# A change to a kernel

A Trainium2 kernel in raw Bass. Each change is traced through the code before it is run; then its result is given, and at the end why.

## The inputs

From the reference program:

~~~python
kernel_name = 'mk_seq_preln_d4_jaxref_r8_28ea6c'
~~~

The reference program's inputs, by name, type and shape:

~~~text
L0_attn_x: float32 [8, 256, 128]
L0_attn_Wq: float32 [128, 128]
L0_attn_Wv: float32 [128, 128]
L0_attn_Wo: float32 [128, 128]
L0_attn_Wg: float32 [128, 128]
L0_attn_beta: float32 [16]
L0_attn_ln_gamma: float32 [128]
L0_attn_ln_beta: float32 [128]
L0_ffn_Wg: float32 [128, 8]
L0_ffn_W1: float32 [8, 128, 512]
L0_ffn_b1: float32 [8, 512]
L0_ffn_W2: float32 [8, 512, 128]
L0_ffn_b2: float32 [8, 128]
L1_attn_wqk: float32 [128, 128]
L1_attn_bqk: float32 [128]
L1_attn_gamma: float32 [2, 128]
L1_attn_beta: float32 [2, 128]
L1_attn_wv: float32 [128, 128]
L1_attn_bv: float32 [128]
L1_attn_rel_bias: float32 [32]
L1_ffn_Wr: float32 [128, 8]
L1_ffn_br: float32 [8]
L1_ffn_W1: float32 [8, 128, 512]
L1_ffn_W2: float32 [8, 512, 128]
L2_attn_omega_raw: float32 [128]
L2_attn_B_weight: float32 [128, 128]
L2_ffn_w12: float32 [8, 256, 128]
L2_ffn_w3: float32 [8, 128, 128]
L2_ffn_shared_w1: float32 [512, 128]
L2_ffn_shared_w2: float32 [512, 128]
L2_ffn_shared_w3: float32 [128, 512]
L2_ffn_router_w: float32 [8, 128]
L2_ffn_expert_bias: float32 [8]
L3_attn_qkv_w: float32 [384, 128]
L3_attn_qkv_b: float32 [384]
L3_attn_proj_w: float32 [128, 128]
L3_attn_proj_b: float32 [128]
L3_ffn_W1: float32 [8, 128, 512]
L3_ffn_b1: float32 [8, 512]
L3_ffn_W2: float32 [8, 512, 128]
L3_ffn_b2: float32 [8, 128]
L3_ffn_Wr: float32 [128, 8]
L3_ffn_br: float32 [8]
~~~

## The kernel

This version passes the check below. Parts that the changes do not touch are left out, as marked.

~~~python
from contextlib import ExitStack
import math
import numpy as np
import concourse.bass as bass
from concourse import mybir
F32 = mybir.dt.float32
BF16 = mybir.dt.bfloat16
I32 = mybir.dt.int32
ALU = mybir.AluOpType
ACT = mybir.ActivationFunctionType
AX = mybir.AxisListType
P = 128
D = 128
NB, L = 8, 256
T = NB * L
NTILE = T // P
CH = 512
NCH = T // CH
TPC = CH // P
# ... lines 20 to 22 left out
EPS = 1e-5
# ... lines 24 to 58 left out
def build(nc, a, out):
# ... lines 60 to 63 left out
    def S(name):
        if name not in sems:
            sems[name] = ctx.enter_context(nc.semaphore(name))
        return sems[name]
    with ctx:
        x_sb = sb("x_sb", [P, NTILE, D])
        xn = sb("xn", [P, NTILE, D])
# ... lines 71 to 73 left out
        buf_c = sb("buf_c", [P, T])
        ident = sb("ident", [P, P])
        ones = sb("ones", [P, P])
        before = sb("before", [P, P])
        stats = sb("stats", [P, NTILE, 6])
        stats2 = sb("stats2", [P, NTILE, 6])
        lnt = sb("lnt", [P, 8, NTILE])
# ... lines 81 to 117 left out
        k_parts = [buf[:].bitcast(BF16)[:, T * z:T * (z + 1)] for buf, z in ((buf_b, 1), (buf_c, 0), (buf_c, 1))]
# ... lines 119 to 143 left out
        tile_seq = sb("tile_seq", [P, 2 * NTILE])
        past = sb("past", [P, 40])
        tile_no = sb("tile_no", [1, 44])
        rt = sb("rt", [P, 24, E * NTILE])
        rs = sb("rs", [P, 24, NTILE])
# ... lines 149 to 151 left out
        place_hot = buf_c[:].bitcast(BF16).rearrange("p (i s) -> p i s", s=P)
        tile_hot = xt[:].bitcast(BF16)[:, 0:3 * 2 * NTILE * 40].rearrange("p (z i j) -> p z i j", z=3, j=40)
# ... lines 154 to 168 left out
        y_rows = nc.dram_tensor("y_rows", [P + 2 * T + 4 * P, D], F32, kind="Internal").ap()
        def bank(n, lo=0, hi=CH):
            return psum[:, n, lo:hi]
        def tile_cols(i):
            return slice(i * P, (i + 1) * P)
        def chunk_cols(c):
            return slice(c * CH, (c + 1) * CH)
# ... lines 176 to 179 left out
        def over_e(ap):
            return ap.rearrange("p (o i) -> p o i", o=1).to_broadcast([P, E, NTILE])
        def over_i(ap):
            return ap.rearrange("p (e o) -> p e o", o=1).to_broadcast([P, E, NTILE])
        def x_rows(i):
            return x_sb[:, i, :]
        def x_chunk(c):
            return x_sb[:, TPC * c:TPC * (c + 1), :].rearrange("p i d -> p (i d)")
        x_flat = a["L0_attn_x"].rearrange("b l d -> (b l) d").rearrange("(i p) d -> p i d", p=P)
        out_flat = out.rearrange("b l d -> (b l) d").rearrange("(i p) d -> p i d", p=P)
        CONSTS = 12
        block = ctx.enter_context(nc.Block())
        class Chain:
            def __init__(self, eng, name):
                self.eng, self.sem, self.n = eng, S(name), 0
            def __call__(self, ins):
                ins.then_inc(self.sem, 1)
                self.n += 1
            def wait(self):
                self.eng.wait_ge(self.sem, self.n)
# ... lines 200 to 214 stand in the diff
            7: dict(k=1, w1=w1_a, w2=w2_a, bias=True, act=ACT.Relu, r=3),
        }
        moe_cfg[1].update(order=1, t0=0, k0=0)
        moe_cfg[3].update(order=2, t0=moe_tiles(2), k0=2)
        moe_cfg[7].update(order=3, t0=moe_tiles(2) + moe_tiles(1), k0=3)
        def sp_moe(sp, n):
            k, k0, nt, t0 = moe_cfg[n]["k"], moe_cfg[n]["k0"], moe_tiles(moe_cfg[n]["k"]), moe_cfg[n]["t0"]
            for c in range(NCH):
                sp.wait_ge(S("xn"), NTILE * n + TPC * (c + 1))
                sp.dma_start(x_rows_dram[P + c * CH:P + (c + 1) * CH, :].rearrange("(i p) d -> p i d", p=P),
                             xn[:, TPC * c:TPC * (c + 1), :]).then_inc(S("x_out"), 16)
            for u in range(4):
                sp.wait_ge(S(f"y_out{u}"), (t0 + nt) * 4)
            for c in range(NCH):
                for kk in range(k):
                    dst = (buf_a, buf_b)[kk][:, chunk_cols(c)].rearrange("p (i d) -> p i d", d=D)
                    src = y_rows[P + kk * T + c * CH:P + kk * T + (c + 1) * CH, :].rearrange("(i p) d -> p i d", p=P)
                    sp.dma_start(dst, src).then_inc(S(f"back{c}"), 16)
# ... lines 233 to 257 left out
        def _(sp):
            for c in range(NCH):
                sp.dma_start(x_sb[:, TPC * c:TPC * (c + 1), :], x_flat[:, TPC * c:TPC * (c + 1), :])\
# ... lines 261 to 288 left out
            sp.dma_start(w_b2[:], a["L2_attn_B_weightT"]).then_inc(S("w4_in"), 16)
            sp.dma_start(om[:, 0:1], a["L2_attn_omega_raw"].rearrange("(p o) -> p o", o=1)).then_inc(S("w4_in"), 16)
# ... lines 291 to 302 left out
            if STAGES > 1:
                sp_moe(sp, 1)
                for dst, src in ((w1_a[:], a["L3_ffn_W1"].rearrange("e p f -> p e f")),
# ... lines 306 to 309 left out
                    sp.dma_start(dst, src).then_inc(S("w_moe7_in"), 16)
            if STAGES > 3:
                sp_moe(sp, 3)
            if STAGES > 6:
                sp.wait_ge(S("offsets"), 1)
                for dst, src in ((w_qkv, a["L3_attn_qkv_wT"]), (b_qk[:], a["L3_attn_qkv_bT"]), (pair_turn[:], a["const_pair"]),
# ... lines 316 to 319 left out
                    sp.dma_start(dst, src).then_inc(S("w6_in"), 16)
# ... lines 321 to 358 left out
        def _(gp):
# ... lines 360 to 370 left out
            for dst, pattern, base, step in ((thr[:], [[P, 40]], 0, 0), (col_no[:], [[1, P]], 0, 0), (row_no[:], [[0, 1]], 0, 1),
                                             (tile_seq[:], [[1, 2 * NTILE]], 1, 0), (past[:], [[0, 10], [P, 4]], P + 2 * T, 1)):
                gp.iota(dst, pattern, base=base, channel_multiplier=step, allow_small_or_imprecise_dtypes=True)\
                    .then_inc(S("consts"), 1)
            gp.iota(tile_no[:], [[1, 44]], base=-1, channel_multiplier=0, allow_small_or_imprecise_dtypes=True)\
                .then_inc(S("consts"), 1)
            gp.dma_start(lam_col[:, 0:1], a["L0_attn_beta"].rearrange("(h o) -> h o", o=1).to_broadcast([RH, D // RH]))\
                .then_inc(S("lam_in"), 16)
            if STAGES > 1:
                pool_moe(gp, 1)
            if STAGES > 3:
                pool_moe(gp, 3)
            if STAGES > 6:
# ... lines 384 to 392 stand in the diff
        def act_block0(act):
            act_norm(act, 0)
            def silu(c):
                act.wait_ge(S("g_ps"), c + 1)
                act.activation(buf_a[:, chunk_cols(c)], bank(4), ACT.Silu).then_inc(S("gate"), 1)
            def ret_rows(c):
                act.wait_ge(S("ret_ps"), c + 1)
                act.activation(buf_c[:, chunk_cols(c)], bank(5), ACT.Copy).then_inc(S("ret_rows"), 1)
            act_xt(act, 0, 0)
            for c in range(NCH):
                if c + 1 < NCH:
                    act_xt(act, 0, c + 1)
# ... lines 405 to 408 left out
            act_norm(act, 0, "r")
# ... lines 410 to 413 left out
        def act_moe(act, n):
            cfg = moe_cfg[n]
            nt, t0 = moe_tiles(cfg["k"]), cfg["t0"]
            act_norm(act, n)
            for c in range(NCH):
                act_xt(act, n, c)
            if n == 1:
                act.wait_ge(S("gap1"), 1)
                act.activation(rs[:, 11, :], rs[:, 10, :], ACT.Exp).then_inc(S("gap_exp1"), 1)
            if n == 3:
                act.wait_ge(S("logits3"), 1)
                act.activation(rt[:, 0, :], rt[:, 7, :], ACT.Sigmoid).then_inc(S("scores3"), 1)
            used, order = NTILE * cfg["k"], cfg["order"]
# ... lines 427 to 432 stand in the diff
                    act.wait_ge(S("moe_h_ps"), j + (t0 - 1))
                act.activation(xst[:, u, :], bank(u, 0, P), ACT.Copy).then_inc(S("moe_xst"), 1)
            def hidden(j, u):
                act.wait_ge(S("moe_ht_ps"), j + (t0 + 1))
                if not (isinstance(j, int) and j < 2):
                    act.wait_ge(S("moe_y_ps"), j + (t0 - 1))
                act.activation(hidt[:, u, :], bank(4 + u), cfg["act"]).then_inc(S("moe_ht"), 1)
            rows(0, 0)
            rows(1, 1)
            def steps(g, last=False):
                for u in range(4):
                    j = g * 4 + u
                    if not (last and u >= 2):
                        rows(j + 2, u % 2)
                    hidden(j, u % 2)
            steps(0)
            with act.Fori(1, nt // 4 - 1) as g:
                steps(g)
            steps(nt // 4 - 1, last=True)
# ... lines 452 to 465 stand in the diff
                act.wait_ge(S("qk_ps2"), c + 1)
                act.activation(hid[:, c % 2, :], bank(2 + c % 2), ACT.Silu, bias=cols1[:, 0:1]).then_inc(S("qk2"), 1)
            def values(c):
# ... lines 469 to 474 stand in the diff
                qk(c)
                if c >= 1:
                    values(c - 1)
            values(NCH - 1)
            for b in range(NB):
                if b >= 2:
# ... lines 481 to 494 stand in the diff
                if c == 0:
                    act.wait_ge(S("pads4"), 2)
                act.wait_ge(S("force_ps4"), c + 1)
                act.activation(wave_a[:, 2 * c:2 * c + 2, P:], bank(2 + c % 2).rearrange("p (b t) -> p b t", t=L),
                               ACT.Copy, scale=float(np.float32(DT) ** 2)).then_inc(S("force4"), 1)
        def act_offsets(act):
            act.wait_ge(S("w_moe7_in"), 16 * 5)
            for e in range(E):
                if e >= 2:
                    act.wait_ge(S("idle_ps"), e - 1)
                for k in range(KF):
                    last = act.activation(idle[:, (e % 2) * KF + k, :], ones[:], ACT.Relu, scale=b1_cols[:, k, e:e + 1])
                last.then_inc(S("idle"), 1)
        def act_proj6(act):
            for c in range(NCH):
# ... lines 510 to 517 stand in the diff
                .then_inc(S("scores5"), 1)
            def chunk(c):
                for m in range(UNITS):
                    n, u = UNITS * c + m, m % 2
                    if not (isinstance(c, int) and n < 2):
                        act.wait_ge(S("h5"), n - 1)
                    act.wait_ge(S("up5"), n + 1)
                    act.activation(hid[:, u, :], bank(u), ACT.Silu).then_inc(S("silu5"), 1)
            chunk(0)
# ... lines 527 to 534 stand in the diff
                for src, part, ready, done in ((hid, 0, "f6", "p0_6"), (hidt, 1, "r6", "p1_6")):
                    for z, parts in enumerate((q_parts, k_parts)):
                        act.wait_ge(S(ready), 2 * c + z + 1)
                        act.activation(parts[part][:, chunk_cols(c)], src[:, z, :], ACT.Copy).then_inc(S(done), 1)
            def steps(g, first=False):
                for i in range(2 * HEADS):
                    n = g * (2 * HEADS) + i
                    act.wait_ge(S("low6"), n + 1)
                    if not (first and i < 4):
                        act.wait_ge(S("t6"), n - 3)
                    for t in range(2):
                        last = act.activation(probs(i)[:, t * L:(t + 1) * L], bank(i % 4, t * L, (t + 1) * L), ACT.Exp,
                                              scale=-1.0, bias=low[:, i % 4, t:t + 1])
                    last.then_inc(S("exp6"), 1)
                    if (i - 1) % 8 in BY_ACT:
                        act.wait_ge(S("t6"), n)
                        if not (first and i < 3):
# ... lines 552 to 554 left out
                    if i % 8 == 1 and not (first and i == 1):
# ... lines 556 to 562 left out
            steps(0, first=True)
# ... lines 564 to 567 left out
        def _(act):
# ... lines 569 to 577 left out
            if STAGES > 4:
                act_block4(act)
# ... lines 580 to 588 left out
        def pe_xt(pe, n, c):
            pe.wait_ge(S("xn"), NTILE * n + TPC * (c + 1))
            if c >= 2:
                pe.wait_ge(S("xt"), NCH * n + c - 1)
            for j in range(TPC):
                last = pe.transpose(bank(c % 2, j * P, (j + 1) * P), xn[:, TPC * c + j, :], ident[:])
            last.then_inc(S("xt_ps"), 1)
        def pe_block0(pe):
            pe.wait_ge(S("w0_in"), 16 * 6)
            def project(c):
                pe.wait_ge(S("xt"), NCH * 0 + c + 1)
                for w, b, used, done in ((w_v, 3, "state", "v_ps"), (w_q, 2, "ret", "q_ps"), (w_g, 4, "gate", "g_ps")):
                    if c >= 1:
                        pe.wait_ge(S(used), 2 * c if used == "state" else c)
                    pe.matmul(bank(b), w[:], xt[:, chunk_cols(c)], start=True, stop=True).then_inc(S(done), 1)
            def turn(c):
# ... lines 605 to 607 left out
                for j in range(TPC):
                    last = pe.transpose(bank(5, j * P, (j + 1) * P), buf_b[:, tile_cols(TPC * c + j)], ident[:])
                last.then_inc(S("ret_ps"), 1)
            pe_xt(pe, 0, 0)
            for c in range(NCH):
                if c + 1 < NCH:
                    pe_xt(pe, 0, c + 1)
# ... lines 615 to 618 left out
            def turn_back(c):
                pe.wait_ge(S("rn_rows"), TPC * (c + 1))
                if c >= 2:
                    pe.wait_ge(S("rn"), c - 1)
                for j in range(TPC):
                    last = pe.transpose(bank(c % 2, j * P, (j + 1) * P), xn[:, TPC * c + j, :], ident[:])
                last.then_inc(S("rn_ps"), 1)
            turn_back(0)
            for c in range(NCH):
# ... lines 628 to 632 left out
                for j in range(TPC):
                    last = pe.matmul(bank(2 + c % 2, j * P, (j + 1) * P), buf_b[:, tile_cols(TPC * c + j)], w_o[:],
                                     start=True, stop=True)
                last.then_inc(S("o_ps"), 1)
        def pe_route(pe, n, w):
            if n == 1:
                pe.wait_ge(S("wr_in"), 16 * 7)
            pe_xt(pe, n, 0)
            for c in range(NCH):
                if c + 1 < NCH:
                    pe_xt(pe, n, c + 1)
                pe.wait_ge(S("xt"), NCH * n + c + 1)
                for i in range(TPC * c, TPC * (c + 1)):
                    last = pe.matmul(bank(2, i * E, (i + 1) * E), xt[:, tile_cols(i)], w[:], start=True, stop=True)
            last.then_inc(S("logit_ps"), 1)
        def pe_moe(pe, n):
# ... lines 649 to 655 left out
            order, used = moe_cfg[n]["order"], NTILE * cfg["k"]
            pe.wait_ge(S("hot_row"), order)
            pe.wait_ge(S("hot_seq"), order)
            for i in range(used):
                if i % NTILE == 0:
                    pe.wait_ge(S("place_hot"), cfg["k0"] + i // NTILE + 1)
# ... lines 662 to 694 left out
            def steps(g, first=False, last=False):
                e = experts(g)
                for u in range(4):
# ... lines 698 to 703 left out
                    if not (first and u == 0):
# ... lines 705 to 707 left out
            steps(0, first=True)
# ... lines 709 to 714 left out
        def pe_block2(pe):
            pe_xt(pe, 2, 0)
            for c in range(NCH):
                if c + 1 < NCH:
                    pe_xt(pe, 2, c + 1)
# ... lines 720 to 725 left out
                for j in range(TPC):
                    last = pe.matmul(bank(4 + c % 2, j * P, (j + 1) * P), xt[:, tile_cols(TPC * c + j)], w_v1[:],
# ... lines 728 to 738 left out
            for b in range(NB):
# ... lines 740 to 747 left out
                pe.matmul(bank(o, 0, P), att_z[:, b % 2, 0:P], buf_c[:, tile_cols(i)], start=True, stop=True)
                pe.matmul(bank(o, P, 2 * P), att_z[:, b % 2, P:2 * P], buf_c[:, tile_cols(i)], start=True, stop=False)
                pe.matmul(bank(o, P, 2 * P), att_z[:, b % 2, 2 * P:3 * P], buf_c[:, tile_cols(i + 1)],
                          start=False, stop=True).then_inc(S("o_ps2"), 1)
        def pe_block4(pe):
            pe_xt(pe, 4, 0)
            for c in range(NCH):
                if c + 1 < NCH:
                    pe_xt(pe, 4, c + 1)
# ... lines 757 to 762 left out
            for c in range(NCH):
                pe.wait_ge(S("solved4"), c // 2 + 1)
                for j in range(TPC):
# ... lines 766 to 768 left out
        def pe_block5(pe):
# ... lines 770 to 772 left out
            def up(c, m):
# ... lines 774 to 776 left out
                wa = w_s1[:, tile_cols(m)] if m < KF else w12[:, m - KF, 0:P]
                wb = w_s2[:, tile_cols(m)] if m < KF else w12[:, m - KF, P:2 * P]
# ... lines 779 to 781 left out
            def down(c, m):
                n, u, e = UNITS * c + m, m % 2, m - KF
                first = isinstance(c, int) and c == 0
                if m == 0 and not first:
# ... lines 786 to 789 left out
                for j in range(TPC):
                    if m < KF:
                        last = pe.matmul(bank(3, j * P, (j + 1) * P), hidt[:, u, tile_cols(j)], w_s3[:, m, :],
                                         start=(m == 0 and j == 0), stop=(m == KF - 1), skip_group_check=True)
                    else:
                        last = pe.matmul(bank(6 + e % 2, j * P, (j + 1) * P), hidt[:, u, tile_cols(j)], w3[:, e, :],
# ... lines 796 to 806 left out
        def pe_offsets(pe):
            pe.wait_ge(S("xt"), 5 * NCH)
            pe.wait_ge(S("force4"), NCH)
            pe.wait_ge(S("w_moe7_in"), 16 * 5)
            for e in range(E):
                pe.wait_ge(S("idle"), e + 1)
                for k in range(KF):
                    lhs, rhs = idle[:, (e % 2) * KF + k, :], w2_a[:, e, k, :]
                    pe.matmul(bank(e // 4, (e % 4) * P, (e % 4 + 1) * P), lhs, rhs, start=(k == 0), stop=(k == KF - 1))
                    last = pe.matmul(bank(2, 0, D), lhs, rhs, start=(e == 0 and k == 0), stop=False)
                last.then_inc(S("idle_ps"), 1)
            for e in range(E):
                last = pe.matmul(bank(2, 0, D), ident[:], b2_all[:, e, :], start=False, stop=(e == E - 1))
            last.then_inc(S("idle_ps"), 1)
        def pe_block6(pe):
            pe.wait_ge(S("w_rot"), 2)
            pe.wait_ge(S("w6_in"), 16 * 7)
            pe.matmul(bank(7, 0, 2), pair_turn[:], b_qk[:, 0:2], start=True, stop=True).then_inc(S("b_rot_ps"), 1)
            pe_xt(pe, 6, 0)
            for c in range(NCH):
                if c + 1 < NCH:
                    pe_xt(pe, 6, c + 1)
                pe.wait_ge(S("xt"), NCH * 6 + c + 1)
                for b, w, free in ((2, w_qkv[:, 0:D], 0), (3, w_rot[:, 0:D], 0),
                                   (4, w_qkv[:, D:2 * D], 1), (5, w_rot[:, D:2 * D], 1)):
                    if c >= 1:
                        pe.wait_ge(S("f6"), 2 * c - 1 + free)
                    pe.matmul(bank(b), w, xt[:, chunk_cols(c)], start=True, stop=True).then_inc(S("qk_ps6"), 1)
                if c >= 1:
                    pe.wait_ge(S("v6"), c)
                for j in range(TPC):
                    last = pe.matmul(bank(6, j * P, (j + 1) * P), xt[:, tile_cols(TPC * c + j)], w_qkv[:, 2 * D:3 * D],
                                     start=True, stop=True)
# ... lines 840 to 906 left out
            for c in range(NCH):
# ... lines 908 to 910 left out
                for j in range(TPC):
                    last = pe.transpose(bank(c % 2, j * P, (j + 1) * P), xn[:, TPC * c + j, :], ident[:])
# ... lines 913 to 916 left out
                for j in range(TPC):
                    last = pe.matmul(bank(2 + c % 2, j * P, (j + 1) * P), buf_a[:, tile_cols(TPC * c + j)], w_p6,
# ... lines 919 to 930 left out
            if STAGES > 3:
                pe_moe(pe, 3)
            if STAGES > 4:
                pe_block4(pe)
            if STAGES > 5:
                pe_block5(pe)
            if STAGES > 6:
                pe_block6(pe)
            if STAGES > 7:
                pe_moe(pe, 7)
        def dve_stats(v, ch, n, c, dst, src):
# ... lines 942 to 964 stand in the diff
            ch.link(v.tensor_scalar(lam_col[:, 3:4], lam_col[:, 2:3], float(np.finfo(np.float32).tiny),
                                    float(np.float32(1.0 - 1e-9)), ALU.max, ALU.min))
            v.wait_ge(S("consts"), CONSTS)
            for r in range(L // P):
                ch(v.tensor_scalar(lam[:, tile_cols(r)], ones[:], lam_col[:, 3:4], None, ALU.mult))
            for c in range(NCH):
                v.wait_ge(S(f"x_in{c}"), 16)
                dve_stats(v, ch, 0, c, stats, x_rows)
            dve_var(v, ch, 0, stats)
            dve_norm(v, ch, 0, x_rows, "xn")
            for c in range(NCH):
                v.wait_ge(S("v_ps"), c + 1)
                if c >= 1:
                    v.wait_ge(S("ret"), c)
                for s in range(CH // L):
                    v.tensor_tensor_scan(state[:, s * L:(s + 1) * L], lam[:],
                                         bank(3, s * L, (s + 1) * L), 0.0, ALU.mult, ALU.add).then_inc(S("state"), 1)
                v.wait_ge(S("state"), 2 * c + 2)
                v.wait_ge(S("q_ps"), c + 1)
                v.tensor_tensor(buf_b[:, chunk_cols(c)], state[:], bank(2), ALU.mult).then_inc(S("ret"), 1)
                if c >= 1:
                    v.wait_ge(S("ret_rows"), c)
                    dve_stats(v, ch, 0, c - 1, stats2, lambda i: buf_c[:, tile_cols(i)])
# ... lines 988 to 994 stand in the diff
                v.wait_ge(S("x_done0"), c + 1)
                dve_stats(v, ch, 1, c, stats, x_rows)
            for c in range(NCH):
                v.wait_ge(S("rn"), c + 1)
                v.wait_ge(S("gate"), c + 1)
                v.tensor_tensor(buf_b[:, chunk_cols(c)], buf_b[:, chunk_cols(c)], buf_a[:, chunk_cols(c)], ALU.mult)\
                    .then_inc(S("gated"), 1)
                if c >= 1:
                    finish(c - 1)
            finish(NCH - 1)
        def dve_choose(v, ch, logits, best, top, one_hot):
# ... lines 1006 to 1010 left out
        def dve_slots(v, ch, n, k):
# ... lines 1012 to 1016 left out
            ch(v.tensor_tensor(em(9), over_i(rs[:, 4, 0:E]), over_e(thr[:, 0:NTILE]), ALU.is_gt))
            ch.link(v.tensor_tensor_scan(rs[:, 5, 0:E], ones[:, 0:E], rs[:, 4, 0:E], 0.0, ALU.mult, ALU.add))
            ch(v.tensor_tensor(rs[:, 5, 8:16], rs[:, 5, 0:E], rs[:, 4, 0:E], ALU.subtract))
            ch.link(v.tensor_reduce(rs[:, 6, 0:E], em(9), AX.X, ALU.add))
            ch.link(v.tensor_tensor_scan(rs[:, 7, 0:E], ones[:, 0:E], rs[:, 6, 0:E], 0.0, ALU.mult, ALU.add))
            ch(v.tensor_tensor(rs[:, 8, 0:E], rs[:, 7, 0:E], rs[:, 6, 0:E], ALU.subtract))
# ... lines 1023 to 1030 left out
            for i in (4, 3, 2, 1, 0):
                done = packed[:, 0:groups] if i == 0 else packed_f[:, i - 1, 0:groups]
                ins = v.scalar_tensor_tensor(out=done, in0=part, scalar=float(E), in1=eid_s[:, 1, i:i + nt - 3:4],
# ... lines 1034 to 1038 left out
                part = done
            ch(v.scalar_tensor_tensor(out=rs[:, 9, 0:E], in0=rs[:, 8, 0:E], scalar=float(P), in1=rs[:, 5, 8:16],
                                      op0=ALU.mult, op1=ALU.subtract))
            ch.link(v.tensor_tensor(em(9), em(8), counts.rearrange("p (e i) -> p e i", e=E), ALU.subtract))
# ... lines 1043 to 1047 left out
            used = k * NTILE
# ... lines 1049 to 1051 left out
            ch.link(v.tensor_tensor(place, slot, start, ALU.subtract))
# ... lines 1053 to 1061 left out
            for c in range(k):
                i = slice(c * NTILE, (c + 1) * NTILE)
                v.tensor_tensor(place_hot[:, i, :], rows_by(place[:, i], P), cols_by(col_no[:], NTILE), ALU.is_equal)\
# ... lines 1065 to 1077 left out
        def dve_moe(v, ch, n):
            cfg = moe_cfg[n]
            k, nt, k0, t0 = cfg["k"], moe_tiles(cfg["k"]), cfg["k0"], cfg["t0"]
            dve_var(v, ch, n, stats)
            dve_norm(v, ch, n, x_rows, "xn")
            v.wait_ge(S("logit_ps"), (n + 1) // 2)
            logits_ps = bank(2, 0, NTILE * E).rearrange("p (i e) -> p e i", e=E)
# ... lines 1085 to 1088 left out
            elif n == 1:
# ... lines 1090 to 1094 left out
                v.tensor_tensor(rs[:, 10, :], rs[:, 2, :], rs[:, 0, :], ALU.subtract).then_inc(S("gap1"), 1)
# ... lines 1096 to 1102 left out
            if n == 1:
                v.wait_ge(S("gap_exp1"), 1)
                ch.link(v.tensor_scalar(rs[:, 12, :], rs[:, 11, :], 1.0, None, ALU.add))
                ch.link(v.reciprocal(rs[:, 14, :], rs[:, 12, :]))
# ... lines 1107 to 1131 left out
            def steps(g, first=False, last=False):
                e = experts(g)
                for u in range(4):
# ... lines 1135 to 1138 left out
                    elif not first:
                        result(g - 1, g * 4 - 1, 3, e[u])
                if last:
                    result(g, g * 4 + 3, 3, e[4])
            steps(0, first=True)
            with v.Fori(1, nt // 4 - 1) as g:
                steps(g)
            steps(nt // 4 - 1, last=True)
            for c in range(NCH):
                v.wait_ge(S(f"back{c}"), 16 * (k0 + k))
                for kk in range(k):
                    if n != 7:
                        v.wait_ge(S("scaled"), 4 * k0 + k * c + kk + 1)
# ... lines 1152 to 1158 stand in the diff
            v.tensor_scalar(table_all[:], ones[0:NBUCKET, :], table[:, 0:1], None, ALU.mult).then_inc(S("table"), 1)
            v.wait_ge(S("bias_ps"), 1)
# ... lines 1161 to 1168 stand in the diff
                v.wait_ge(S("v_ps2"), c + 1)
                v.tensor_tensor(hidt[:, c % 2, :].rearrange("p (i d) -> p i d", d=D),
                                bank(4 + c % 2).rearrange("p (i d) -> p i d", d=D),
                                bv1[:].rearrange("p (o d) -> p o d", o=1).to_broadcast([P, TPC, D]), ALU.add)\
                    .then_inc(S("v_lin2"), 1)
                v.wait_ge(S("qk2"), c + 1)
                v.tensor_scalar(buf_a[:, chunk_cols(c)], hid[:, c % 2, :], cols1[:, 1:2], cols1[:, 3:4], ALU.mult, ALU.add)\
                    .then_inc(S("k2_q"), 1)
                v.wait_ge(S("k2_q"), c + 1)
                v.tensor_scalar(buf_b[:, chunk_cols(c)], hid[:, c % 2, :], cols1[:, 2:3], cols1[:, 4:5], ALU.mult, ALU.add)\
                    .then_inc(S("k2"), 1)
            v.wait_ge(S("rel_in"), 16)
            def zed(b):
# ... lines 1182 to 1191 left out
                v.wait_ge(S("z2"), b + 1)
                ch.link(v.reciprocal(att_r[:, u, :], att_z[:, u, :]))
                ch.link(v.tensor_tensor(att_r[:, u, 0:P], att_r[:, u, 0:P], causal[:], ALU.mult))
                ch.link(v.tensor_tensor(att_r[:, u, L:L + P], att_r[:, u, L:L + P], causal[:], ALU.mult))
            def phi(b):
                u = b % 2
                v.wait_ge(S("gelu2"), b + 1)
                v.tensor_tensor(att_z[:, u, :], att_g[:, u, :], att_r[:, u, :], ALU.mult).then_inc(S("phi2"), 1)
            def add(b):
                v.wait_ge(S("o_ps2"), b + 1)
                rows = x_sb[:, 2 * b:2 * b + 2, :].rearrange("p i d -> p (i d)")
                v.tensor_tensor(rows, rows, bank(2 + b % 2, 0, 2 * P), ALU.add).then_inc(S("x_add2"), 1)
# ... lines 1204 to 1210 stand in the diff
                if b + 1 < NB:
                    zed(b + 1)
                    phi(b + 1)
                add(b)
        def dve_block4(v, ch):
            v.wait_ge(S("ln4"), 1)
            ch.link(v.tensor_scalar(om[:, 4:5], om[:, 0:1], 0.0, None, ALU.max))
            ch.link(v.tensor_tensor(om[:, 5:6], om[:, 4:5], om[:, 3:4], ALU.add))
            ch.link(v.tensor_scalar(wave[:, 0, 0:1], om[:, 5:6], float(np.float32(DT) ** 2) / 2, None, ALU.mult))
            for k in range(8):
                d = wave[:, 0, k:k + 1]
                ch.link(v.tensor_scalar(wave[:, 1, k:k + 1], d, -2.0, 2.0, ALU.mult, ALU.add))
                if k < 7:
                    ch.link(v.tensor_scalar(om[:, 6:7], d, -2.0, 4.0, ALU.mult, ALU.add))
# ... lines 1225 to 1232 stand in the diff
            def step(h, ins):
                ch(ins)
                marks[h] = ch.n
            for k in range(7):
                s_ = 1 << k
                two_c = wave[:, 1, k:k + 1]
                for part in range(2):
                    for h in range(2):
                        q = slice(NH * h, NH * (h + 1))
                        if k == 0 and part == 0:
                            v.wait_ge(S("force4"), 2 * h + 2)
                        else:
                            v.wait_ge(S("dve_steps"), marks[h])
                        if part == 0:
                            step(h, v.scalar_tensor_tensor(out=dst[:, q, P:], in0=src[:, q, P - s_:3 * P - s_], scalar=two_c,
                                                           in1=src[:, q, P:], op0=ALU.mult, op1=ALU.add))
                        else:
                            lo = P if s_ < P // 2 else 2 * P
                            step(h, v.tensor_tensor(dst[:, q, lo:], dst[:, q, lo:], src[:, q, lo - 2 * s_:3 * P - 2 * s_],
                                                    ALU.add))
                src, dst = dst, src
            for h in range(2):
                q = slice(NH * h, NH * (h + 1))
                v.wait_ge(S("dve_steps"), marks[h])
                v.scalar_tensor_tensor(out=src[:, q, 2 * P:], in0=src[:, q, P:2 * P], scalar=wave[:, 1, 7:8],
                                       in1=src[:, q, 2 * P:], op0=ALU.mult, op1=ALU.add).then_inc(S("solved4"), 1)
            assert src is wave_b
            if STAGES > 6:
                dve_offsets(v, ch)
            for c in range(NCH):
# ... lines 1263 to 1269 stand in the diff
            for half in range(2):
                ch(v.tensor_tensor(b2_all[:, 4 * half:4 * half + 4, :],
                                   off_sum[:].rearrange("p (o d) -> p o d", o=1).to_broadcast([P, 4, D]),
                                   bank(half).rearrange("p (e d) -> p e d", e=4), ALU.subtract))
# ... lines 1274 to 1281 stand in the diff
            ch.link(v.scalar_tensor_tensor(out=em(5), in0=em(1), scalar=NEG, in1=em(7), op0=ALU.mult, op1=ALU.add))
            dve_choose(v, ch, 5, 2, 3, 2)
            ch.link(v.tensor_tensor(rt[:, 9, :], rt[:, 1, :], rt[:, 2, :], ALU.add))
            ch.link(v.tensor_tensor(rt[:, 10, :], rt[:, 0, :], rt[:, 9, :], ALU.mult))
            def product(c, m):
                n, u = c * UNITS + m, m % 2
                v.wait_ge(S("silu5"), n + 1)
                if not (isinstance(n, int) and n < 2):
                    v.wait_ge(S("down5"), n - 1)
                v.tensor_tensor(hidt[:, u, :], hid[:, u, :], bank(4 + u), ALU.mult).then_inc(S("h5"), 1)
            def add(c, m):
# ... lines 1293 to 1296 left out
                rows = x_sb[:, bass.ds(c * TPC, TPC), :]
# ... lines 1298 to 1302 left out
                for j in range(TPC):
                    row = x_sb[:, bass.ds(c * TPC + j, 1), :].rearrange("p o d -> p (o d)")
                    last = v.scalar_tensor_tensor(out=row, in0=bank(6 + e % 2, j * P, (j + 1) * P),
                                                  scalar=rt[:, 10, bass.ds(c * TPC + (e * NTILE + j), 1)],
                                                  in1=row, op0=ALU.mult, op1=ALU.add)
                last.then_inc(S("acc5"), 1)
            def chunk(c):
                for m in range(UNITS):
                    product(c, m)
                    if m > KF - 1 and m - 1 >= KF - 1:
                        add(c, m - 1)
                add(c, UNITS - 1)
            chunk(0)
            with v.Fori(1, NCH) as c:
                chunk(c)
# ... lines 1318 to 1332 stand in the diff
            both = [P, 2, L]
            def two(ap):
                return ap.rearrange("p (b t) -> p b t", t=L)
            for c in range(NCH):
                for z in range(2):
                    v.wait_ge(S("qk_ps6"), 4 * c + 2 * z + 2)
                    cos, sin = (rope[:, 2 * z + y:2 * z + y + 1, :].to_broadcast(both) for y in range(2))
                    ch(v.scalar_tensor_tensor(out=two(hid[:, z, :]), in0=two(bank(2 + 2 * z)), scalar=b_qk[:, z:z + 1],
                                              in1=cos, op0=ALU.add, op1=ALU.mult))
                    ch.link(v.scalar_tensor_tensor(out=two(hidt[:, z, :]), in0=two(bank(3 + 2 * z)),
                                                   scalar=b_rot[:, z:z + 1], in1=sin, op0=ALU.add, op1=ALU.mult))
                    v.tensor_tensor(hid[:, z, :], hid[:, z, :], hidt[:, z, :], ALU.add).then_inc(S("f6"), 1)
                for z, parts in enumerate((q_parts, k_parts)):
                    v.wait_ge(S("f6"), 2 * c + z + 1)
                    v.wait_ge(S("p0_6"), 2 * c + z + 1)
                    v.tensor_tensor(hidt[:, z, :], hid[:, z, :], parts[0][:, chunk_cols(c)], ALU.subtract)\
# ... lines 1349 to 1351 left out
                v.tensor_tensor(xn[:, TPC * c:TPC * (c + 1), :],
                                bank(6).rearrange("p (i d) -> p i d", d=D),
                                bv6.rearrange("p (o d) -> p o d", o=1).to_broadcast([P, TPC, D]), ALU.add)\
                    .then_inc(S("v6"), 1)
                for z, (parts, done) in enumerate(((q_parts, "q6"), (k_parts, "k6"))):
                    v.wait_ge(S("r6"), 2 * c + z + 1)
                    v.wait_ge(S("p1_6"), 2 * c + z + 1)
                    v.tensor_tensor(parts[2][:, chunk_cols(c)], hidt[:, z, :], parts[1][:, chunk_cols(c)], ALU.subtract)\
                        .then_inc(S(done), 1)
                    v.wait_ge(S(done), c + 1)
# ... lines 1362 to 1365 left out
            def values(g, u):
# ... lines 1367 to 1369 left out
                for t in range(2):
                    last = v.tensor_scalar(v_seq[:, u, t, :, 0:HD],
                                           xn[:, bass.ds(s * 2 + t, 1), :].rearrange("p o (h d) -> p (o h) d", h=HEADS),
# ... lines 1373 to 1388 left out
            def divide(s, half):
                v.wait_ge(S("tok6"), s * 2 + (half + 1))
                v.reciprocal(inv_sum[:], bank(5)[:, HD::32]).then_inc(S("inv6"), 1)
                v.wait_ge(S("inv6"), s * 2 + (half + 1))
                for t in range(2):
                    cols = slice(half * D // 2, (half + 1) * D // 2)
                    h = HEADS // 2
                    last = v.tensor_tensor(
                        xn[:, bass.ds(s * 2 + t, 1), cols].rearrange("p o (h d) -> p (o h) d", h=h),
# ... lines 1398 to 1404 left out
            def steps(g, last=False):
                for i in range(2 * HEADS):
                    if not (last and i + 2 >= 2 * HEADS):
                        lows(g, i + 2)
                    if i % 8 not in BY_ACT:
# ... lines 1410 to 1415 left out
                    if i == 1 and not (isinstance(g, int) and g == 0):
                        values(g, 1)
            steps(0)
            with v.Fori(1, NB // 2 - 1) as g:
                steps(g)
            steps(NB // 2 - 1, last=True)
            divide(NB - 1, 1)
            for c in range(NCH):
                v.wait_ge(S("proj_ps6"), c + 1)
                ch.link(v.tensor_tensor(x_chunk(c), x_chunk(c), bank(2 + c % 2), ALU.add))
                rows = x_sb[:, TPC * c:TPC * (c + 1), :]
# ... lines 1427 to 1433 stand in the diff
            dve_block0(v, ch)
            if STAGES > 2:
                dve_rel_bias(v, ch)
            if STAGES > 1:
                dve_moe(v, ch, 1)
            if STAGES > 2:
                dve_block2(v, ch)
            if STAGES > 3:
                dve_moe(v, ch, 3)
            if STAGES > 4:
                dve_block4(v, ch)
# ... lines 1445 to 1475 left out
~~~

## The check

Each version is built for the chip and then run in the instruction-level simulator with its race detector on. The run must end, and the outputs must be finite and agree with the reference within bounds. A version can fail by a data race, a semaphore race, a deadlock, NaN or inf, wrong values, a read of memory that it has not written, or a refusal by the build. The simulator fills memory that was never written with NaN and refuses most reads of bytes that still belong to an earlier tile.

## Change 1, to the kernel above

~~~diff
--- before.py
+++ after.py
@@ -200,15 +200,16 @@
             def link(self, ins):
                 self(ins)
                 self.wait()
-        BY_ACT = (1, 4, 6)
+        BY_ACT = (2, 4, 6)
         def copied(g, i):
             if i < 0:
                 g, i = g - 1, i + 2 * HEADS
             own = [h for h in range(8) if (h in BY_ACT) == (i % 8 in BY_ACT)]
             count = i // 8 * len(own) + sum(h <= i % 8 for h in own)
             return S("pt_act6" if i % 8 in BY_ACT else "pt_dve6"), g * (4 * len(own)) + count
-        def norm_no(n, tag):
-            return n + 1 + (n > 0 or tag == "r")
+        BY_CHUNK = (2, 4, 5, 6)
+        def norm_no(n, tag="x", c=0):
+            return 1 + c + (n > 0 or tag == "r") + sum(NCH if m in BY_CHUNK else 1 for m in range(n))
         moe_cfg = {
             1: dict(k=2, w1=w1_a, w2=w2_a, bias=True, act=ACT.Relu, r=0),
             3: dict(k=1, w1=w1_b, w2=w2_b, bias=False, act=ACT.Gelu, r=1),
@@ -384,9 +385,10 @@
                 pool_block6(gp)
             if STAGES > 7:
                 pool_moe(gp, 7)
-        def act_norm(act, n, tag="x"):
-            act.wait_ge(S("var"), norm_no(n, tag))
-            act.activation(lnt[:, 7, :], lnt[:, 6, :], ACT.Sqrt).then_inc(S("sd"), 1)
+        def act_norm(act, n, tag="x", c=None):
+            act.wait_ge(S("var"), norm_no(n, tag, c or 0))
+            i = slice(0, NTILE) if c is None else slice(TPC * c, TPC * (c + 1))
+            act.activation(lnt[:, 7, i], lnt[:, 6, i], ACT.Sqrt).then_inc(S("sd"), 1)
         def act_xt(act, n, c):
             act.wait_ge(S("xt_ps"), NCH * n + c + 1)
             act.activation(xt[:, chunk_cols(c)], bank(c % 2), ACT.Copy).then_inc(S("xt"), 1)
@@ -427,6 +429,8 @@
             act.wait_ge(S("tile_hot"), moe_cfg[n]["order"])
             act.activation(tile_hot[:, 2, 0:used, 0:nt], tile_hot[:, 0, 0:used, 0:nt], ACT.Copy, scale=row_no[:, 0:1])\
                 .then_inc(S("hot_row"), 1)
+            if n == 1:
+                act_omega(act)
             def rows(j, u):
                 act.wait_ge(S("moe_xst_ps"), j + (t0 + 1))
                 if not (isinstance(j, int) and j < 2):
@@ -452,14 +456,16 @@
             if n != 7:
                 act.wait_ge(S("shares"), order)
                 for c in range(NCH):
+                    if c >= 2:
+                        act_norm(act, n + 1, c=c - 2)
                     act.wait_ge(S(f"back{c}"), 16 * (cfg["k0"] + cfg["k"]))
                     for kk in range(cfg["k"]):
                         for i in range(TPC * c, TPC * (c + 1)):
                             buf = (buf_a, buf_b)[kk][:, tile_cols(i)]
                             last = act.activation(buf, buf, ACT.Copy, scale=rs[:, 14 + kk, i:i + 1])
                         last.then_inc(S("scaled"), 1)
+                act_norm(act, n + 1, c=2)
         def act_block2(act):
-            act_norm(act, 2)
             def qk(c):
                 if c >= 2:
                     act.wait_ge(S("k2"), c - 1)
@@ -469,6 +475,7 @@
                 act.wait_ge(S("v_lin2"), c + 1)
                 act.activation(buf_c[:, chunk_cols(c)], hidt[:, c % 2, :], ACT.Silu).then_inc(S("v2"), 1)
             act_xt(act, 2, 0)
+            act_norm(act, 2, c=3)
             for c in range(NCH):
                 if c + 1 < NCH:
                     act_xt(act, 2, c + 1)
@@ -481,14 +488,16 @@
                     act.wait_ge(S("phi2"), b - 1)
                 act.wait_ge(S("z2"), b + 1)
                 act.activation(att_g[:, b % 2, :], att_z[:, b % 2, :], ACT.Gelu).then_inc(S("gelu2"), 1)
-        def act_block4(act):
+        def act_omega(act):
+            act.wait_ge(S("w4_in"), 16 * 2)
             act.activation(om[:, 1:2], om[:, 0:1], ACT.Abs).then_inc(S("abs4"), 1)
             act.wait_ge(S("abs4"), 1)
             act.activation(om[:, 2:3], om[:, 1:2], ACT.Exp, scale=-1.0).then_inc(S("exp4"), 1)
             act.wait_ge(S("exp4"), 1)
             act.activation(om[:, 3:4], om[:, 2:3], ACT.Ln, bias=1.0).then_inc(S("ln4"), 1)
-            act_norm(act, 4)
+        def act_block4(act):
             act_xt(act, 4, 0)
+            act_norm(act, 4, c=3)
             for c in range(NCH):
                 if c + 1 < NCH:
                     act_xt(act, 4, c + 1)
@@ -510,8 +519,11 @@
                 act.wait_ge(S("ot_ps6"), c + 1)
                 act.activation(buf_a[:, chunk_cols(c)], bank(c % 2), ACT.Copy).then_inc(S("ot6"), 1)
         def act_block5(act):
-            act_norm(act, 5)
-            for c in range(NCH):
+            for c in range(NCH - 1):
+                act_norm(act, 5, c=c)
+            act_xt(act, 5, 0)
+            act_norm(act, 5, c=3)
+            for c in range(1, NCH):
                 act_xt(act, 5, c)
             act.wait_ge(S("logit_ps"), 3)
             act.activation(em(0), bank(2, 0, NTILE * E).rearrange("p (i e) -> p e i", e=E), ACT.Sigmoid)\
@@ -527,8 +539,10 @@
             with act.Fori(1, NCH) as c:
                 chunk(c)
         def act_block6(act):
-            act_norm(act, 6)
+            for c in range(NCH - 1):
+                act_norm(act, 6, c=c)
             act_xt(act, 6, 0)
+            act_norm(act, 6, c=3)
             for c in range(NCH):
                 if c + 1 < NCH:
                     act_xt(act, 6, c + 1)
@@ -942,23 +956,33 @@
             for i in range(TPC * c, TPC * (c + 1)):
                 last = v.bn_stats(dst[:, i, :], src(i))
             ch(last)
-        def dve_var(v, ch, n, st, tag="x"):
+        def dve_var(v, ch, n, st, tag="x", c=None):
             ch.wait()
-            me, mo, qe, qo = st[:, :, 1], st[:, :, 4], st[:, :, 2], st[:, :, 5]
-            ch(v.tensor_tensor(lnt[:, 1, :], me, mo, ALU.add))
-            ch(v.tensor_tensor(lnt[:, 2, :], me, mo, ALU.subtract))
-            ch.link(v.tensor_tensor(lnt[:, 3, :], qe, qo, ALU.add))
-            ch(v.tensor_scalar(lnt[:, 0, :], lnt[:, 1, :], 0.5, None, ALU.mult))
-            ch.link(v.tensor_tensor(lnt[:, 4, :], lnt[:, 2, :], lnt[:, 2, :], ALU.mult))
-            ch.link(v.scalar_tensor_tensor(out=lnt[:, 2, :], in0=lnt[:, 4, :], scalar=D / 4.0, in1=lnt[:, 3, :],
+            i = slice(0, NTILE) if c is None else slice(TPC * c, TPC * (c + 1))
+            me, mo, qe, qo = st[:, i, 1], st[:, i, 4], st[:, i, 2], st[:, i, 5]
+            ch(v.tensor_tensor(lnt[:, 1, i], me, mo, ALU.add))
+            ch(v.tensor_tensor(lnt[:, 2, i], me, mo, ALU.subtract))
+            ch.link(v.tensor_tensor(lnt[:, 3, i], qe, qo, ALU.add))
+            ch(v.tensor_scalar(lnt[:, 0, i], lnt[:, 1, i], 0.5, None, ALU.mult))
+            ch.link(v.tensor_tensor(lnt[:, 4, i], lnt[:, 2, i], lnt[:, 2, i], ALU.mult))
+            ch.link(v.scalar_tensor_tensor(out=lnt[:, 2, i], in0=lnt[:, 4, i], scalar=D / 4.0, in1=lnt[:, 3, i],
                                            op0=ALU.mult, op1=ALU.add))
-            v.tensor_scalar(lnt[:, 6, :], lnt[:, 2, :], 1.0 / D, EPS, ALU.mult, ALU.add).then_inc(S("var"), 1)
-            v.wait_ge(S("sd"), norm_no(n, tag))
-            ch.link(v.reciprocal(lnt[:, 5, :], lnt[:, 7, :]))
-        def dve_norm(v, ch, n, src, done):
-            for i in range(NTILE):
+            v.tensor_scalar(lnt[:, 6, i], lnt[:, 2, i], 1.0 / D, EPS, ALU.mult, ALU.add).then_inc(S("var"), 1)
+        def dve_norm(v, ch, n, src, done, tag="x", c=None):
+            first, end = (0, NTILE) if c is None else (TPC * c, TPC * (c + 1))
+            v.wait_ge(S("sd"), norm_no(n, tag, c or 0))
+            ch.link(v.reciprocal(lnt[:, 5, first:end], lnt[:, 7, first:end]))
+            for i in range(first, end):
                 v.tensor_scalar(xn[:, i, :], src(i), lnt[:, 0, i:i + 1], lnt[:, 5, i:i + 1], ALU.subtract, ALU.mult)\
                     .then_inc(S(done), 1)
+        def dve_next(v, ch, n, c):
+            dve_stats(v, ch, n, c, stats, x_rows)
+            if n in BY_CHUNK:
+                dve_var(v, ch, n, stats, c=c)
+                if c > 0:
+                    dve_norm(v, ch, n, x_rows, "xn", c=c - 1)
+                if c == NCH - 1:
+                    dve_norm(v, ch, n, x_rows, "xn", c=c)
         def dve_block0(v, ch):
             v.wait_ge(S("lam_exp"), 1)
             ch.link(v.tensor_scalar(lam_col[:, 2:3], lam_col[:, 1:2], -1.0, 1.0, ALU.mult, ALU.add))
@@ -988,7 +1012,7 @@
             v.wait_ge(S("ret_rows"), NCH)
             dve_stats(v, ch, 0, NCH - 1, stats2, lambda i: buf_c[:, tile_cols(i)])
             dve_var(v, ch, 0, stats2, "r")
-            dve_norm(v, ch, 0, lambda i: buf_c[:, tile_cols(i)], "rn_rows")
+            dve_norm(v, ch, 0, lambda i: buf_c[:, tile_cols(i)], "rn_rows", "r")
             def finish(c):
                 v.wait_ge(S("o_ps"), c + 1)
                 v.tensor_tensor(x_chunk(c), x_chunk(c), bank(2 + c % 2), ALU.add).then_inc(S("x_done0"), 1)
@@ -1152,7 +1176,7 @@
                     ch.link(v.tensor_tensor(x_chunk(c), x_chunk(c), (buf_a, buf_b)[kk][:, chunk_cols(c)], ALU.add))
                 v.sem_inc(S(f"x_done{n}"), 1)
                 if n < 7:
-                    dve_stats(v, ch, n + 1, c, stats, x_rows)
+                    dve_next(v, ch, n + 1, c)
         def dve_rel_bias(v, ch):
             v.wait_ge(S("w2_in"), 16 * 8)
             v.wait_ge(S("consts"), CONSTS)
@@ -1161,8 +1185,6 @@
             v.tensor_scalar(bias_row[:], bank(7, 0, BIASW), math.sqrt(D) / STD, -MU / STD, ALU.mult, ALU.add)\
                 .then_inc(S("bias_row"), 1)
         def dve_block2(v, ch):
-            dve_var(v, ch, 2, stats)
-            dve_norm(v, ch, 2, x_rows, "xn")
             for c in range(NCH):
                 if c >= 2:
                     v.wait_ge(S("v2"), c - 1)
@@ -1204,7 +1226,7 @@
                 if b % 2:
                     v.wait_ge(S("x_add2"), b + 1)
                     v.sem_inc(S("x_done2"), 1)
-                    dve_stats(v, ch, 3, b // 2, stats, x_rows)
+                    dve_next(v, ch, 3, b // 2)
             zed(0)
             phi(0)
             for b in range(NB):
@@ -1225,8 +1247,6 @@
                     ch.link(v.tensor_tensor(wave[:, 0, k + 1:k + 2], d, om[:, 6:7], ALU.mult))
             v.memset(wave_a[:, :, 0:P], 0.0).then_inc(S("pads4"), 1)
             v.memset(wave_b[:, :, 0:P], 0.0).then_inc(S("pads4"), 1)
-            dve_var(v, ch, 4, stats)
-            dve_norm(v, ch, 4, x_rows, "xn")
             src, dst = wave_a, wave_b
             NH = NB // 2
             marks = [0, 0]
@@ -1263,7 +1283,7 @@
                 v.wait_ge(S("v_ps4"), c + 1)
                 v.tensor_tensor(x_chunk(c), x_chunk(c), bank(4 + c), ALU.add).then_inc(S("x_done4"), 1)
                 v.wait_ge(S("x_done4"), c + 1)
-                dve_stats(v, ch, 5, c, stats, x_rows)
+                dve_next(v, ch, 5, c)
         def dve_offsets(v, ch):
             v.wait_ge(S("idle_ps"), E + 1)
             ch.link(v.tensor_copy(off_sum[:], bank(2, 0, D)))
@@ -1274,8 +1294,6 @@
             ch.wait()
             v.sem_inc(S("offsets"), 1)
         def dve_block5(v, ch):
-            dve_var(v, ch, 5, stats)
-            dve_norm(v, ch, 5, x_rows, "xn")
             v.wait_ge(S("scores5"), 1)
             ch.link(v.tensor_tensor(em(7), em(0), over_i(rbias[2][:]), ALU.add))
             dve_choose(v, ch, 7, 0, 1, 1)
@@ -1318,15 +1336,13 @@
             v.wait_ge(S("acc5"), NCH * (E + 1))
             v.sem_inc(S("x_done5"), NCH)
             for c in range(NCH):
-                dve_stats(v, ch, 6, c, stats, x_rows)
+                dve_next(v, ch, 6, c)
         def dve_block6(v, ch):
             v.wait_ge(S("w6_in"), 16 * 7)
             pairs = w_qkv[:, 0:2 * D].rearrange("p (i z) -> p z i", z=2)
             turned = w_rot.rearrange("p (i z) -> p z i", z=2)
             v.tensor_scalar(turned[:, 0, :], pairs[:, 1, :], -1.0, None, ALU.mult).then_inc(S("w_rot"), 1)
             v.tensor_copy(turned[:, 1, :], pairs[:, 0, :]).then_inc(S("w_rot"), 1)
-            dve_var(v, ch, 6, stats)
-            dve_norm(v, ch, 6, x_rows, "xn")
             v.wait_ge(S("b_rot_ps"), 1)
             v.tensor_copy(b_rot[:], bank(7, 0, 2)).then_inc(S("b_rot"), 1)
             v.wait_ge(S("b_rot"), 1)
@@ -1427,7 +1443,7 @@
                 v.tensor_tensor(rows, rows, pb6.rearrange("p (o d) -> p o d", o=1).to_broadcast([P, TPC, D]), ALU.add)\
                     .then_inc(S("x_done6"), 1)
                 v.wait_ge(S("x_done6"), c + 1)
-                dve_stats(v, ch, 7, c, stats, x_rows)
+                dve_next(v, ch, 7, c)
         @block.vector
         def _(v):
             ch = Chain(v, "dve_steps")
~~~

### Trace

1. Hunks in order.
 - `BY_ACT` becomes (2,4,6). `norm_no` gains a chunk argument and `BY_CHUNK = (2,4,5,6)`.
 - `act_norm` takes `c` and slices `lnt` rows 6 and 7; it waits `var` and increments `sd`.
 - `act_moe` calls `act_omega` when n == 1, then runs `act_norm(n+1, c)` inside and after its scaling loop.
 - `act_block2`: whole norm gone, `act_norm(2, c=3)` after `act_xt(2, 0)`.
 - `act_omega` is split off with a wait on `w4_in`; `act_block4` gets the same norm placement.
 - `act_block5` and `act_block6`: chunks 0..2, `act_xt(…, 0)`, chunk 3.
 - `dve_var` loses its `sd` wait and reciprocal to `dve_norm`; both take chunks. `dve_next` is new.
 - Block 0 passes "r"; four `dve_stats` calls in the moe tail, blocks 2, 4 and 6, and that of block 5, become `dve_next`; blocks 2, 4, 5 and 6 lose their own var/norm pairs.

2. Does `norm_no` match the increments? Norm 0 x gives 1, r gives 2, norm 1 gives 1+1+1 = 3. Norm 2 gives 4+c, so 4..7; norm 3 gives 8; norm 4 gives 9..12; norm 5 13..16; norm 6 17..20; norm 7 gives 21. `dve_var` adds one to `var` per call and `act_norm` one to `sd` per call, in that order on both engines. The numbering agrees.

3. `lnt` accesses by chunk. `dve_var` writes columns `4c..4c+3` of rows 0 to 4 and 6. ACT reads row 6 only after `var`, and DVE reads row 7 only after `sd`. The row 0 write is on the chain, and `ch.link(v.reciprocal(...))` waits for the chain before `xn` reads row 0. The next norm rewrites row 6 only after the DVE has waited for all of the previous norm's `sd` counts. No unordered pair appears.

4. `BY_ACT`. Index 2 leaves the DVE's set and index 1 joins it. `copied` rebuilds its counts from the set: three and five per eight, as before. On ACT, head 2 is now copied at i = 3, which falls outside the visible exemption `first and i < 3`; its body is left out, as is the DVE copy body, so nothing is decided there.

5. `act_omega`. SP prints two DMAs on `w4_in`, `w_b2` and `om`, both before `sp_moe(sp, 1)`. The wait is 32, the sum of those two; further increments on left-out lines cannot be judged. The Trainium skill's DMA page says only the full count proves that data has landed, and 32 is full for the two printed. Can SP fail to reach them? The `om` DMA precedes the `x_out` DMAs of moe 1 on the SP queue, and ACT's later row copies depend on those, so this wait adds no visible cycle. `ln4` is incremented earlier than before, which its DVE wait accepts.

6. Moe 1 tail with norm 2, by hand.
 - c = 0: DVE needs `back0` and `scaled`, then raises `var` to 4.
 - c = 1: ACT has scaled chunk 1 without needing a norm; DVE raises `var` to 5 and waits `sd` 4. ACT at c = 2 runs `act_norm(2, c=0)` first, giving 4.
 - c = 2: ACT scales chunk 2; DVE raises `var` to 6 and waits `sd` 5, given by ACT at c = 3.
 - c = 3: DVE raises `var` to 7 and waits `sd` 6, given after ACT's loop. DVE then waits `sd` 7.
 
 ACT's `act_xt(act, 2, 0)` stands before that last norm and waits `xt_ps` 9. `pe_block2` opens with `pe_xt(pe, 2, 0)`, which needs `xn` 36, reached by the DVE's chunk 0 norm. PE supplies 9, ACT gives `sd` 7, and the DVE goes on.

7. Does the early `xn` write race with moe 1's readers? SP's `x_out` reads and the PE transposes precede the routed rows; `back` is issued only after all `y_out` waits, and the DVE waits `back`. `xt`, overlaid by `tile_hot`, is rewritten only after PE transposes that follow `pe_moe` on PE. These are ordered.

8. Norm 4 in the moe 3 tail repeats the pattern: `sd` 12 needs `xt_ps` 17, and `pe_block4` opens with `pe_xt(pe, 4, 0)`. It resolves.

9. Norm 5 in block 4's tail. `dve_offsets` comes first and waits for its PE work, which needs `xt` 20, supplied by norm 4's four copies. Then c = 0..3 raises `var` to 13..16. ACT gives `sd` 13, 14 and 15, then waits `xt_ps` 21. PE's opening lines for block 5 are left out, but the visible `pe_route` body starts its transposes with only an `xn` wait for n = 5. No cycle is visible in the printed lines.

10. Norm 6 in block 5's tail. The DVE runs `dve_next(v, ch, 6, c)` for c = 0..3 at the end of `dve_block5`. `var` goes 17, 18, 19, 20. `dve_norm(c=0)` waits `sd` 17, c = 1 waits 18, c = 2 waits 19; ACT's first loop in `act_block6` gives these three. At c = 3 the branch `if c == NCH - 1` runs `dve_norm(..., c=3)`, which waits `sd` 20.
 
 Who gives 20? `act_norm(act, 6, c=3)`, which stands after `act_xt(act, 6, 0)`. That call waits `S("xt_ps") >= 4*6 + 1 = 25`.
 
 Who gives 25? Norms 0..5 supply 24 in four steps each; `turn_back` uses `rn_ps`. Only `pe_xt(pe, 6, 0)` supplies the twenty-fifth.

11. Can PE reach it? `pe_block6` begins with `pe.wait_ge(S("w_rot"), 2)`, then `w6_in`, the `b_rot_ps` matmul, and only then `pe_xt(pe, 6, 0)`. The two `w_rot` increments are the `tensor_scalar` and `tensor_copy` on `turned`, in `dve_block6`, on the DVE. They follow the tail of `dve_block5` in that engine's stream. Before the change, those writes preceded norm 6's `dve_var`; moving the norm into the block 5 tail puts its final wait ahead of them.
 
 The circle is DVE on `sd` 20, ACT on `xt_ps` 25, PE on `w_rot` 2, DVE. Other printed increments of `w_rot` do not exist, and no timing breaks it.

12. Weighing. The numbering, `lnt` slices, `xn` reuse and norms 2 and 4 hold; the hidden copy bodies for `BY_ACT` and left-out `w4_in` users remain unjudged. The three-engine cycle at norm 6 is certain on every schedule. The forecast is that all three engines stop there for ever and the run does not end.

Verdict before the run: it deadlocks (chance of passing: 3 in 100).

### Result

The version deadlocked.

~~~text
DeadlockException: Deadlock detected!
simulate(): machine quiescent with 25 timeline(s) still parked — deadlock:
  core 0 I-146: parked on SemWait { wait: SyncWait { sync_type: semaphore, id: 128, ant_name: Some("q6"), wait_mode: sem_ge_imm, wait_value: Some(1), wait_reg: None }, receive_overhead_ns: 0 }
  core 0 I-1650: parked on SemWait { wait: SyncWait { sync_type: semaphore, id: 149, ant_name: Some("xt_ps"), wait_mode: sem_ge_imm, wait_value: Some(25), wait_reg: None }, receive_overhead_ns: 8 }
  core 0 I-4391: parked on SemWait { wait: SyncWait { sync_type: semaphore, id: 232, ant_name: Some("w_rot"), wait_mode: sem_ge_imm, wait_value: Some(2), wait_reg: None }, receive_overhead_ns: 12 }
[cut]
~~~

## Trying a fix

Steps 10 and 11 found this: the message parks I-1650 on `xt_ps` 25 and I-4391 on `w_rot` 2; the `sd` 20 waiter is cut. Repair PE's order: `pe_xt(pe, 6, 0)` needs neither weight, and the DVE's writes stay put. Blocks 2 and 4 already begin so.

~~~diff
--- before.py
+++ after.py
@@ -834,8 +834,8 @@
             last.then_inc(S("idle_ps"), 1)
         def pe_block6(pe):
+            pe_xt(pe, 6, 0)
             pe.wait_ge(S("w_rot"), 2)
             pe.wait_ge(S("w6_in"), 16 * 7)
             pe.matmul(bank(7, 0, 2), pair_turn[:], b_qk[:, 0:2], start=True, stop=True).then_inc(S("b_rot_ps"), 1)
-            pe_xt(pe, 6, 0)
             for c in range(NCH):
                 if c + 1 < NCH:
~~~

Norm 6's chunk 0 brings `xn` to 100, so PE raises `xt_ps` to 25, ACT gives `sd` 20, and the DVE reaches `w_rot`. Bank 0 is free by then: the DVE's products waited for every `silu5` before that norm. No count changes. The remaining risk is a second fault hidden so far, chiefly the `BY_ACT` copies, whose bodies are left out; a pass is still more likely. Chance of passing: 76 in 100.

The patched version passed the check.

The pass confirms that moving `pe_xt(pe, 6, 0)` first ends the circle, with the new `BY_ACT` and every chunk norm kept; the patched version was not run on a chip. This cures the fault and gives up no part of the change. Moving the two `w_rot` writes ahead of the `dve_next` loop would also break the circle, but where `w_rot` lies is left out. No hunk was tested alone.

## Why change 1 failed

The deciding rule, from the code, is that each engine's stream stops at its unmet wait, so no increment behind that wait can help to meet it. Before the change, both `w_rot` writes stood ahead of `dve_var(v, ch, 6, stats)` in `dve_block6`, so PE's wait for them did not depend on norm 6's `sd`; and ACT ran its whole norm 6 ahead of `act_xt(act, 6, 0)`, so `sd` did not wait for PE. A chip would hang too: the Trainium skill's page on debugging hangs lists unsatisfiable semaphore waits as a cause.

The trace in hindsight. The forecast before the first run was right, and by the true cause; steps 10 and 11 decided it.

Step 9 leaned on left-out opening lines of block 5. ACT parked in block 6 shows that `xt_ps` had got past 21, so norm 5 did not block; nor did norms 2 and 4 or the early `w4_in` wait. The patched version keeps the new `BY_ACT` and `act_omega`, so its pass answers, under the simulator, the doubts left open in steps 4 and 5.

To carry over. When a wait is moved earlier in one engine's stream, list the increments it now precedes on that engine, and check whether the engine that must satisfy it, directly or through other engines, first waits for one of them.
